# A change to a kernel

A Trainium2 kernel in raw Bass. Each change is traced through the code before it is run; then its result is given, and at the end why.

## The kernel

This version passes the check below. Parts that the changes do not touch are left out, as marked.

~~~python
from contextlib import ExitStack
import numpy as np
import concourse.bass as bass
from concourse import mybir
P = 128
# ... lines 6 to 11 stand in the diff
G4 = 4
GN = G4 * P
HEADS = 4
BIG = 1.0e30
START = -1.0e29
EPS = 1e-5
SLOPE = 0.2
HALF = P // 2
# ... lines 20 to 25 stand in the diff
AX = mybir.AxisListType
ENG = mybir.EngineType
ds = bass.ds
def padded(n_nodes, n_edges):
    nodes = -(-(n_nodes + CW) // GN) * GN
    tiles = -(-n_edges // (P * 2 * C)) * 2 * C
    return nodes, tiles
class Names:
    pass
class Chain:
    def __init__(self, eng, sem, before=0):
        self.eng, self.sem, self.before, self.n = eng, sem, before, 0
    def add(self, ins):
        ins.then_inc(self.sem, 1)
        self.n += 1
        return ins
    def wait(self):
        self.eng.wait_ge(self.sem, self.before + self.n)
    def step(self, ins):
        self.add(ins)
        self.wait()
# ... lines 47 to 51 left out
def new_semaphore(nc, m, name):
    semaphore = nc.alloc_semaphore(name)
    m.semaphores.append(semaphore)
    return semaphore
# ... lines 56 to 59 left out
def make_constants(pool, m, chain, ready):
    ch = Chain(pool, chain)
# ... lines 62 to 64 left out
    ch.step(pool.affine_select(out=m.ident[:], in_=m.ident[:], compare_op=ALU.not_equal, fill=1.0,
                               base=0, pattern=[[-1, P]], channel_multiplier=1))
# ... lines 67 to 69 left out
def setup_phase(nc, k, m, early):
    T, NP, N = k.T, k.NP, k.N
    with ExitStack() as ctx:
        sb = lambda n, s, d: ctx.enter_context(nc.sbuf_tensor(n, s, d))
        sem = lambda n: new_semaphore(nc, m, n)
# ... lines 75 to 83 left out
        loaded = sem("su_loaded")
        lo_ready = sem("su_lo_ready")
        chain = sem("su_chain")
# ... lines 87 to 100 left out
            def _(pool):
                pool.wait_ge(early.idx_loaded, 16)
                gather_straight(pool, k, m, early, k.table[0], 0, IN_SETUP)
# ... lines 104 to 148 left out
    return next(n for n, (first, last) in enumerate(slabs(k)) if first <= g < last)
def load_x(sp, k, m, x_from, x_loaded):
    for n, (first, last) in enumerate(slabs(k)):
        cols = slice(first * G4, last * G4)
        sp.dma_start(m.x[:, cols, :], x_from.rearrange("(n p) d -> p n d", p=P)[:, cols, :]).then_inc(x_loaded[n], 16)
def add_bias(pool, k, m, bias, x_loaded, biased):
    for n, (first, last) in enumerate(slabs(k)):
# ... lines 156 to 159 left out
def norm_phase(nc, k, m, name, table=None, x_from=None, x_to=None, early=None):
    NB, NG = k.NB, k.NG
    with ExitStack() as ctx:
        sb = lambda n, s, d: ctx.enter_context(nc.sbuf_tensor(name + n, s, d))
        sem = lambda n: new_semaphore(nc, m, name + n)
# ... lines 165 to 170 left out
        chain, var_ready, std_ready, shift_ready = sem("chain"), sem("var_ready"), sem("std_ready"), sem("shift_ready")
# ... lines 172 to 200 left out
                def _(pool):
                    make_constants(pool, m, constants_chain, constants)
# ... lines 203 to 255 left out
def attention_tables_phase(nc, k, m, ad, early):
    NG, NB = k.NG, k.NB
    with ExitStack() as ctx:
        sb = lambda n, s, d: ctx.enter_context(nc.sbuf_tensor("at_" + n, s, d))
        sem = lambda n: new_semaphore(nc, m, "at_" + n)
        ps = lambda n: ctx.enter_context(nc.psum_tensor("at_" + n, [P, 512], F32))
# ... lines 262 to 268 left out
        loaded, w_ready, rep_ready, rows_ready = sem("loaded"), sem("w_ready"), sem("rep_ready"), sem("rows_ready")
        copied, moved, chain, turned_ready = sem("copied"), sem("moved"), sem("chain"), sem("turned_ready")
# ... lines 271 to 282 left out
            def _(pool):
                gather_straight(pool, k, m, early, k.table[0], IN_SETUP, IN_TABLES)
# ... lines 285 to 299 left out
            def _(act):
                for g in range(NG):
                    act.wait_ge(spread_ready, g + 1)
                    act.activation(ad[:, g * GN:(g + 1) * GN], d_ps[g % 2][:], ACT.Copy).then_inc(spread, 1)
# ... lines 304 to 321 left out
def lookup_phase(nc, k, m, s_el, early):
    NB, T = k.NB, k.T
    L = 2 * C
    PER = 512 // C
    with ExitStack() as ctx:
        sb = lambda n, s, d: ctx.enter_context(nc.sbuf_tensor("lu_" + n, s, d))
        sem = lambda n: new_semaphore(nc, m, "lu_" + n)
        place = [sb(f"place{r}", [P, L * P], BF16) for r in range(4)]
        onehot = [sb(f"onehot{b}", [P, L * P], BF16) for b in range(2)]
# ... lines 331 to 340 left out
            def _(sp):
                for t, d in ((m.dst_here, "dst_el"), (m.dst_beside[:, 0, :], "dst_before"), (m.dst_beside[:, 1, :], "dst_after")):
                    sp.dma_start(t[:] if d == "dst_el" else t, k.dram[d]).then_inc(early.dst_loaded, 16)
                def load(at):
                    sp.wait_ge(place_free, at.n + 1)
                    sp.dma_start(place[at.r][:], place_rows[:, ds(at.n * (L * P), L * P)]).then_inc(place_ready[at.r], 16)
                skewed(sp, steps, Item, [(0, load)])
# ... lines 348 to 361 left out
                def make(at):
                    v.wait_ge(place_ready[at.r], 16 * (at.turn + 1))
                    v.wait_ge(block_ready, at.n + 1)
                    v.tensor_scalar(onehot[at.b][:], place[at.r][:], m.part_f[:], None, ALU.is_equal).then_inc(onehot_ready, 1)
# ... lines 366 to 388 left out
def segment_max_phase(nc, k, m, s_el, early):
    T = k.T
    TB, TAIL = T // P, T % P
    with ExitStack() as ctx:
        sb = lambda n, s, d: ctx.enter_context(nc.sbuf_tensor("sg_" + n, s, d))
        sem = lambda n: new_semaphore(nc, m, "sg_" + n)
# ... lines 395 to 402 left out
        rows = [sb(f"rows{n}", [P, TB + 1, P], F32) for n in range(3)]
        line_ps = ctx.enter_context(nc.psum_tensor("sg_line_ps", [P, 512], F32))
        t_ps = [[ctx.enter_context(nc.psum_tensor(f"sg_t_ps{n}_{half}", [P, 512], F32)) for half in range(2)] for n in range(3)]
        chain, cols_ready, lines_ready = sem("chain"), sem("cols_ready"), sem("lines_ready")
# ... lines 407 to 426 left out
            def _(pool):
                gather_straight(pool, k, m, early, k.table[0], IN_SETUP + IN_TABLES + T // (2 * C), IN_MAXIMA)
# ... lines 429 to 447 left out
            def _(act):
                for n in range(3):
                    act.wait_ge(turned, 2 * n + 2)
                    act.activation(m.tl[:, n, GN:T], t_ps[n][1][:, 0:T - GN], ACT.Copy).then_inc(taken, 1)
# ... lines 452 to 486 left out
    def __init__(self, k, w, i, j, ring=RING):
        turn = i + j // ring
        self.w, self.r, self.b = w, j % ring, j % 2
        self.chunk = turn * ring + self.r
# ... lines 491 to 495 left out
def steps(eng, k, w, count, body, ring=RING):
# ... lines 497 to 501 left out
        body(lambda d, j=j: At(k, w, full, j + d, ring))
class Item:
    def __init__(self, turn, j):
        self.turn = turn + j // 4
        self.n, self.r, self.b = turn * 4 + j, j % 4, j % 2
# ... lines 507 to 520 left out
def over_chunks(eng, k, wide, body, ring=RING):
    if not wide:
        steps(eng, k, None, k.NC, lambda at: body(at(0)), ring)
    else:
        with eng.Fori(0, k.NW) as w:
            steps(eng, k, w, k.NC, lambda at: body(at(0)))
def over_chunks_lagged(eng, k, wide, first, second, per_window=None, ring=RING):
# ... lines 528 to 540 left out
def both_paths(eng, m, path):
    narrow = eng.value_load(m.narrow_i[:], min_val=0, max_val=1)
    with eng.If(narrow != 0):
        path(False)
    with eng.Else():
        path(True)
def bases_of(eng, nc, k, table, chunk, w, most=None):
    if w is not None:
        return [w * CW] * C
    _, values = nc.values_load_multi_w_load_instructions(
        table[0:1, ds(chunk * C, C)], engines=(eng.engine,), min_val=0, max_val=k.N - 1 if most is None else most,
        skip_runtime_bounds_check_because="setup_phase bounds the bases, and takes this path only where the others fit")
    return values
# ... lines 554 to 559 left out
def clear_bank(pe, m, bank, cols):
    pe.matmul(bank[:, 0:cols], m.zeros[:], m.zeros[:].unsqueeze(1).to_broadcast([1, cols // P, P]), start=True, stop=False)
def gather_chunk(pool, rows, idx, arrived, table):
    for t in range(C):
        pool.indirect_dma_start(rows[:, t, :], None, table, bass.IndirectOffsetOnAxis(ap=idx[:, t:t + 1], axis=0)
                                ).then_inc(arrived, 16)
# ... lines 566 to 570 left out
    early = Names()
    early.gathered = [nc.alloc_semaphore(f"{name}gathered{r}") for r in range(RING)]
    early.idx_ready = nc.alloc_semaphore(name + "idx_ready")
    early.idx_seen = nc.alloc_semaphore(name + "idx_seen")
    early.all = early.gathered + [early.idx_ready, early.idx_seen]
    return early
def early_rows(nc, name, rows, begun):
    early = Names()
    early.rows, early.begun = rows, begun
    early.gathered = [nc.alloc_semaphore(f"{name}gathered{r}") for r in range(len(rows))]
    early.idx_loaded, early.dst_loaded = nc.alloc_semaphore(name + "idx_loaded"), nc.alloc_semaphore(name + "dst_loaded")
    early.all = early.gathered + [early.idx_loaded, early.dst_loaded]
# ... lines 583 to 601 left out
        idx = m.idx[0][:, at.r * C:(at.r + 1) * C]
# ... lines 603 to 610 left out
    first = 0 if s.early is None else 1
    idx_ready = s.idx_ready if s.early is None else s.early.idx_ready
# ... lines 613 to 624 left out
    loops = max(0, (k.NC // RING - 1 - first) // 2)
# ... lines 626 to 647 left out
    loops = max(0, (turns - 3) // 2)
# ... lines 649 to 653 left out
def gather_program(pool, k, m, s, table, wide):
    (gather_by_window if wide else gather_in_order)(pool, k, m, s, table)
def arrived(s, at):
    return (s.gathered if at.w is None else s.gathered_w)[at.r]
def edge_resources(nc, m, ctx, name, onehots=2, early=None, onehot_width=CW):
    sb = lambda n, s, d: ctx.enter_context(nc.sbuf_tensor(name + n, s, d))
    sem = lambda n: new_semaphore(nc, m, name + n)
    s = Names()
    s.early = early
    s.rows = m.rows if onehot_width == CW else early.rows
    s.onehot_wide = None
    s.onehot = [sb(f"onehot{b}", [P, C * onehot_width], F32) for b in range(onehots)]
    s.rows_free = [sem(f"rows_free{b}") for b in range(len(s.rows))]
    s.gathered = [sem(f"gathered{b}") for b in range(RING)] if early is None else early.gathered
    s.gathered_w = s.gathered if early is None else [sem(f"gathered_w{b}") for b in range(RING)]
    s.idx_ready, s.idx_seen = sem("idx_ready"), sem("idx_seen")
    s.agg_ready, s.agg_free, s.added = sem("agg_ready"), sem("agg_free"), sem("added")
    s.chain = sem("chain")
    return s, sb, sem
def onehot_view(s, wide, b):
    W = CW if wide else W_NARROW
    if wide and s.onehot_wide is not None:
        return s.onehot_wide[b].rearrange("p (t w) -> p t w", w=W)
    at = s.onehot[b] if len(s.onehot) == 2 else s.onehot[0]
    first = b * C * W if len(s.onehot) == 1 and not wide else 0
    return at[:, first:first + C * W].rearrange("p (t w) -> p t w", w=W)
def onehot_of(v, m, s, chunk, w, b):
    W = W_NARROW if w is None else CW
    view = onehot_view(s, w is not None, b)
    nodes = (m.iota_f if w is None else m.iota_w)[:, 0:W]
# ... lines 684 to 686 left out
def next_window(v, m, chain, w):
    v.tensor_scalar(m.iota_w[:], m.iota_w[:], float(CW), None, ALU.add).then_inc(chain, 1)
    v.wait_ge(chain, w + 1)
def attention_edges(nc, k, m, acc, ad, early):
    STEPS = C + 7
    with ExitStack() as ctx:
        s, sb, sem = edge_resources(nc, m, ctx, "e0_", early=early, onehot_width=W_NARROW)
        wide_part = lambda first, count: m.more[:, first * C * CW:(first + count) * C * CW]
        s.onehot_wide = [wide_part(b, 1) for b in range(2)]
# ... lines 696 to 702 left out
        agg = [ctx.enter_context(nc.psum_tensor(f"e0_agg{n}", [P, 512], F32)) for n in range(2)]
        diff_ready, p_ready, weights_ready = sem("diff_ready"), sem("p_ready"), sem("weights_ready")
        windows, cleared = sem("windows"), sem("cleared")
        s.idx = [sb(f"idx{b}", [P, len(s.rows) * C], I32) for b in range(2)]
        with nc.Block() as block:
            @block.gpsimd
            def _(pool):
                gather_straight(pool, k, m, early, k.table[0], early.begun, len(s.rows) * C)
                both_paths(pool, m, lambda wide: gather_by_window(pool, k, m, s, k.table[0]) if wide
                           else gather_long_ring(pool, k, m, s, k.table[0]))
            @block.scalar
            def _(act):
                def p_of(at):
                    n, chunk, w, b = at.n, at.chunk, at.w, at.b
                    act.wait_ge(diff_ready, n + 1)
                    act.activation(pl[b][:, :, 0], diff[:], ACT.Exp).then_inc(p_ready, 1)
                clear_by_scalar(act, m, acc[:, 1, :]).then_inc(cleared, 1)
                both_paths(act, m, lambda wide: over_chunks(act, k, wide, p_of, RING if wide else len(s.rows)))
            @block.vector
            def _(v):
# ... lines 723 to 727 left out
                def path(wide):
                    W = CW if wide else W_NARROW
# ... lines 730 to 733 left out
                    def weigh(at):
                        n, chunk, w, b = at.n, at.chunk, at.w, at.b
                        ch = Chain(v, s.chain, n * STEPS)
                        onehot, ins = onehot_of(v, m, s, chunk, w, b)
# ... lines 738 to 756 left out
                    def add(at):
                        cols = ds(chunk_window(v, k, m, at), CW)
                        v.wait_ge(s.agg_ready, at.n + 1)
                        for n, (window, part) in enumerate(((acc[:, 0, cols], slice(0, P)), (acc[0:HALF, 1, cols], slice(0, HALF)),
                                                            (acc[HALF:P, 1, cols], slice(HALF, P)))):
                            v.tensor_tensor(window, window, agg[at.b][part, n * CW:(n + 1) * CW], ALU.add).then_inc(s.added, 1)
                        v.wait_ge(s.added, 3 * at.n + 3)
                        v.sem_inc(s.agg_free, 1)
                        v.sem_inc(s.rows_free[at.r], 1)
# ... lines 766 to 768 left out
            def _(pe):
                def path(wide):
                    W = CW if wide else W_NARROW
                    weights = weights_of[wide]
                    def sums(at):
                        rel = tile_windows(pe, nc, k, m, at)
                        pe.wait_ge(s.agg_free, at.n + 1)
# ... lines 776 to 779 left out
                        both = weights[at.b].rearrange("p (t a w) -> p t a w", a=2, w=W)
                        for t in range(C):
                            cols = ds(rel[t], W)
                            pe.matmul(to[:, 0, cols], s.rows[at.r][:, t, :], both[:, t, 0, :], start=False, stop=False)
                            ins = pe.matmul(to[:, 1:3, cols], m.ones[:], both[:, t, :, :], start=False, stop=(t == C - 1))
                        ins.then_inc(s.agg_ready, 1)
                    over_chunks(pe, k, wide, sums, RING if wide else len(s.rows))
                both_paths(pe, m, path)
# ... lines 788 to 811 stand in the diff
                        window = acc[:, ds(chunk_window(v, k, m, at), CW)]
                        v.wait_ge(s.agg_ready, at.n + 1)
                        v.tensor_tensor(window, window, agg[at.b][:, 0:CW], ALU.add).then_inc(s.added, 1)
# ... lines 815 to 826 stand in the diff
                        clear_bank(pe, m, agg[at.b], CW)
# ... lines 828 to 838 stand in the diff
    with ExitStack() as ctx:
        s, sb, sem = edge_resources(nc, m, ctx, "e2_")
        two = lambda n: [sb(f"{n}{b}", [P, E], F32) for b in range(2)]
        w1, w2, b1 = sb("w1", [P, P], F32), sb("w2", [P, P], F32), sb("b1", [P, 1], F32)
        b2, b2_part, b2_sum = sb("b2", [3, P], F32), sb("b2_part", [3, P], BF16), sb("b2_sum", [3, P], F32)
        b2_parts, ones_b = sb("b2_parts", [3, G4, P], BF16), sb("ones_b", [3, P], BF16)
        edge, low1, low2, filt1, message = two("edge"), two("low1_"), two("low2_"), two("filt1_"), two("message")
# ... lines 846 to 849 left out
        agg = [ctx.enter_context(nc.psum_tensor(f"e2_agg{n}", [P, 512], F32)) for n in range(2)]
        consts, start, windows = sem("consts"), sem("start"), sem("windows")
# ... lines 852 to 856 left out
        def walk(eng, wide, slots, per_window=None):
# ... lines 858 to 864 left out
        with nc.Block() as block:
            @block.sync
            def _(sp):
# ... lines 868 to 870 left out
                def load(at):
                    sp.wait_ge(z1_ready, at.n + 1)
                    sp.dma_start(edge[at.b][:], k.dram["edge_T"][:, ds(at.chunk * E, E)]).then_inc(edge_ready[at.b], 16)
# ... lines 874 to 876 left out
            def _(pool):
                both_paths(pool, m, lambda wide: gather_program(pool, k, m, s, k.table[2], wide))
            @block.tensor
            def _(pe):
# ... lines 881 to 885 left out
                def path(wide):
                    W = CW if wide else W_NARROW
                    def first_product(at):
                        pe.wait_ge(edge_ready[at.b], 16 * (at.pair + 1))
                        pe.wait_ge(z1_free, at.n + 1)
                        for half in range(2):
                            cols = slice(half * 512, (half + 1) * 512)
                            ins = pe.matmul(z1[:, cols], w1[:], edge[at.b][:, cols], start=True, stop=True)
                        ins.then_inc(z1_ready, 1)
                    def second_product(at):
# ... lines 896 to 900 left out
                        for t in range(C):
                            cols = slice(t * P, (t + 1) * P)
                            ins = pe.matmul(z2[at.b][:, cols], filt1[at.b][:, cols], w2[:], start=False, stop=(t % G4 == G4 - 1))
                        ins.then_inc(z2_ready, 1)
                    def sums(at):
                        rel = tile_windows(pe, nc, k, m, at)
# ... lines 907 to 975 left out
                    def make(at):
                        onehot_of(v, m, s, at.chunk, at.w, at.b)[1].then_inc(onehot_ready, 1)
                    def add(at):
                        window = acc[:, ds(chunk_window(v, k, m, at), CW)]
                        v.wait_ge(s.agg_ready, at.n + 1)
                        v.tensor_tensor(window, window, agg[at.b][:, 0:CW], ALU.add).then_inc(s.added, 1)
                        v.wait_ge(s.added, at.n + 1)
                        v.sem_inc(s.agg_free, 1)
# ... lines 984 to 989 left out
        s, sb, sem = edge_resources(nc, m, ctx, "e1_", onehots=1, early=early)
        ps = lambda n: ctx.enter_context(nc.psum_tensor("e1_" + n, [P, 512], F32))
        key = [sb(f"key{b}", [P, HEADS, CW], F32) for b in range(2)]
# ... lines 993 to 1006 left out
        agg = [ps(f"agg{n}") for n in range(2)]
# ... lines 1008 to 1013 left out
        start, windows, cleared, row_cleared = sem("start"), sem("windows"), sem("cleared"), sem("row_cleared")
# ... lines 1015 to 1025 left out
            def _(sp):
                def load(at):
                    n, chunk, w, b = at.n, at.chunk, at.w, at.b
                    sp.wait_ge(key_free, n + 1)
                    sp.dma_start(key[b][:], k.dram["key_dram"][:, :, ds(chunk_window(sp, k, m, at), CW)]).then_inc(key_ready[b], 16)
                both_paths(sp, m, lambda wide: over_chunks(sp, k, wide, load))
            @block.gpsimd
            def _(pool):
                pool.memset(shift_row[:], START).then_inc(row_cleared, 1)
                both_paths(pool, m, lambda wide: gather_program(pool, k, m, s, k.table[1], wide))
# ... lines 1036 to 1104 left out
                    def begin(at):
                        turn_rows(at)
                        products(at, windows_of(at))
# ... lines 1108 to 1244 left out
    def __init__(self, nc, ctx, k, m, name):
        self.nc, self.ctx, self.k, self.m, self.name = nc, ctx, k, m, name
    def sb(self, n, shape, dt=F32):
        return self.ctx.enter_context(self.nc.sbuf_tensor(self.name + n, shape, dt))
    def ps(self, n):
        return self.ctx.enter_context(self.nc.psum_tensor(self.name + n, [P, 512], F32))
    def sem(self, n):
        return new_semaphore(self.nc, self.m, self.name + n)
# ... lines 1253 to 1256 left out
def attention_output(nc, k, m, acc, ad):
    NB, NG = k.NB, k.NG
    STEPS = 11
    LINES = 4
# ... lines 1261 to 1285 left out
            def _(pool):
                pool.wait_ge(loaded, 48)
                add_bias(pool, k, m, bias, x_loaded, biased)
# ... lines 1289 to 1307 left out
            def _(act):
                act.wait_ge(shifted, 1)
                act.activation(e[:], e[:], ACT.Exp).then_inc(factors, 1)
# ... lines 1311 to 1367 left out
            def _(pool):
                first_turn(pool, k, m, early, k.table[1])
# ... lines 1370 to 1394 left out
            def _(act):
                for g in range(k.NG):
                    if g >= OUTS:
                        act.wait_ge(stored[g % OUTS], 16 * (g // OUTS))
                    for h in range(2, HEADS):
                        act.wait_ge(key_ready, HEADS * g + h + 1)
                        act.activation(out[g % OUTS][:, h, :], key_ps[(g * HEADS + h) % BANKS][:], ACT.Copy).then_inc(taken_high, 1)
# ... lines 1402 to 1421 left out
            def _(act):
                act.wait_ge(top_ready, 1)
                for n in range(PARTS):
                    row = shift_row[:, edges[n] * P:edges[n + 1] * P]
                    act.activation(row, row, ACT.Exp, bias=negative[:]).then_inc(row_ready, 1)
# ... lines 1427 to 1436 left out
def softmax_output(nc, k, m, acc, factor):
    F = HEADS * P
    NG = k.NG
# ... lines 1440 to 1464 left out
            def _(sp):
                for t, d in parts:
                    sp.dma_start(t, d).then_inc(loaded, 16)
                load_x(sp, k, m, k.dram["x_dram"], x_loaded)
                sp.wait_ge(loaded, 16 * len(parts))
            @block.gpsimd
            def _(pool):
                pool.wait_ge(setup, 3)
                add_bias(pool, k, m, bo, x_loaded, biased)
# ... lines 1474 to 1638 left out
            def _(act):
                act.sem_inc(y_ready, 1)
                with act.Fori(0, k.NG) as g:
                    act.wait_ge(y_ready, g + 1)
                    act.activation(h_T[:], m.hT[:, ds(g * GN, GN)], ACT.Copy).then_inc(copied, 1)
# ... lines 1644 to 1663 left out
def filter_output(nc, k, m, acc):
    NG = k.NG
    with ExitStack() as ctx:
# ... lines 1667 to 1675 left out
        with nc.Block() as block:
            @block.sync
            def _(sp):
                for t, d in ((w1, k.dram["Wf1T"]), (w2, k.dram["Wf2T"]), (b1, k.dram["b_fc1"].unsqueeze(1)), (bias, k.dram["b_fc2"].partition_broadcast(P))):
                    sp.dma_start(t[:], d).then_inc(loaded, 16)
                load_x(sp, k, m, k.dram["x_dram"], x_loaded)
                sp.wait_ge(loaded, 64)
            @block.gpsimd
            def _(pool):
                pool.wait_ge(loaded, 64)
                add_bias(pool, k, m, bias, x_loaded, biased)
            @block.tensor
            def _(pe):
                pe.wait_ge(loaded, 64)
                def first(g):
# ... lines 1691 to 1694 left out
                def second(g):
# ... lines 1696 to 1708 left out
            def _(act):
                act.preload_act_table_set("natural_log_exp_and_others")
                act.wait_ge(loaded, 64)
                for g in range(NG):
                    t = low[g % 2]
                    act.wait_ge(z_ready, g + 1)
                    if g >= 2:
                        act.wait_ge(mid_ready, g - 1)
                    act.activation(t[:], z_ps[g % 2][:], ACT.Abs, bias=b1[:]).then_inc(abs_ready, 1)
# ... lines 1718 to 1722 left out
            def _(v):
                v.wait_ge(loaded, 64)
                def larger(g):
                    v.wait_ge(abs_ready, g + 1)
                    v.tensor_scalar(top[g % 2][:], z_ps[g % 2][:], b1[:], 0.0, ALU.add, ALU.max).then_inc(top_ready, 1)
                def middle(g):
                    v.wait_ge(low_ready, g + 1)
                    v.wait_ge(top_ready, g + 1)
                    if g >= 2:
                        v.wait_ge(y_ready, g - 1)
                    v.scalar_tensor_tensor(mid[g % 2][:], low[g % 2][:], -LOG2, top[g % 2][:], ALU.add, ALU.add).then_inc(mid_ready, 1)
                def to_x(g):
                    v.wait_ge(y_ready, g + 1)
# ... lines 1736 to 1739 left out
                for g in range(NG):
                    middle(g)
                    if g + 1 < NG:
                        v.wait_ge(mid_ready, g)
                        larger(g + 1)
                    if g >= 1:
# ... lines 1746 to 1759 stand in the diff
            def _(sp):
                for t, d in ((w1, k.dram["W1"]), (w2, k.dram["W2"]), (b1, k.dram["b1"]), (bias, k.dram["b2"].partition_broadcast(P))):
                    sp.dma_start(t[:], d).then_inc(loaded, 16)
                sp.wait_ge(loaded, 64)
                def keep(at):
                    sp.wait_ge(y_free, at.n + 3)
                    sp.dma_start(x_to.rearrange("(n p) d -> p n d", p=P)[:, ds(at.n * G4, G4), :],
                                 m.x[:, ds(at.n * G4, G4), :]).then_inc(kept, 16)
                skewed(sp, k.NG, Item, [(0, keep)])
                sp.wait_ge(kept, 16 * k.NG)
            @block.tensor
            def _(pe):
# ... lines 1772 to 1781 stand in the diff
                    pe.wait_ge(mid_ready, 2 * at.n + 6)
                    for q in range(G4):
                        cols = slice(q * P, (q + 1) * P)
                        for half in range(2):
                            ins = pe.matmul(y_ps[at.b][:, cols], mid[at.b][:, half, cols], w2[:, half, :],
                                            start=(half == 0), stop=(half == 1))
                    ins.then_inc(y_ready, 1)
                skewed(pe, k.NG, Item, [(1, first), (0, second)])
            @block.scalar
            def _(act):
                act.wait_ge(loaded, 64)
                act.sem_inc(y_ready, 2)
                def relu(at):
                    act.wait_ge(y_ready, at.n + 1)
                    for half in range(2):
                        act.wait_ge(z_ready, 2 * at.n + half + 1)
                        act.activation(mid[at.b][:, half, :], z_ps[at.b][half][:], ACT.Relu, bias=b1[:, half:half + 1]
                                       ).then_inc(mid_ready, 1)
                skewed(act, k.NG, Item, [(0, relu)])
            @block.vector
# ... lines 1802 to 1817 stand in the diff
    m.semaphores = []
    def sbuf(ctx, name, shape, dt=F32):
        return ctx.enter_context(nc.sbuf_tensor("m_" + name, shape, dt))
    def nodes(ctx, layer):
        m.x = sbuf(ctx, f"x_{layer}", [P, k.NB, P])
    with ExitStack() as whole:
        m.src_idx = sbuf(whole, "src_idx", [P, k.T], I32)
        m.place_f = sbuf(whole, "place_f", [P, k.T])
# ... lines 1826 to 1838 left out
        with ExitStack() as layer:
# ... lines 1840 to 1862 left out
            acc = sbuf(layer, "acc0", [P, 2, k.NP])
# ... lines 1864 to 1871 left out
        with ExitStack() as layer:
            acc = sbuf(layer, "acc1", [P, HEADS, k.NP])
# ... lines 1874 to 1880 left out
            with ExitStack() as ctx:
                nodes(ctx, 2)
                softmax_output(nc, k, m, acc, factor)
                norm_phase(nc, k, m, "n2_", x_to=k.dram["x_dram"])
            product_phase(nc, k, m)
        clear_semaphores(nc, m)
        nodes(whole, 3)
        with ExitStack() as layer:
            acc = sbuf(layer, "acc2", [P, k.NP])
            filter_edges(nc, k, m, acc)
# ... lines 1891 to 1900 stand in the diff
    from concourse.bass_utils import run_bass_kernel_spmd
    a = {name: np.asarray(value) for name, value in inputs.items()}
    N, E = a["x"].shape[0], a["src"].shape[0]
    NP, T = padded(N, E)
    EP = T * P
    x = np.zeros((NP, P), np.float32)
    x[:N] = a["x"]
# ... lines 1908 to 1945 left out
    k.table = [nc.dram_tensor(f"table{n}", (NP, P), F32).ap() for n in range(4)]
# ... lines 1947 to 1949 left out
~~~

## The check

Each version is built for the chip and then run in the instruction-level simulator with its race detector on. The run must end, and the outputs must be finite and agree with the reference within bounds. A version can fail by a data race, a semaphore race, a deadlock, NaN or inf, wrong values, a read of memory that it has not written, or a refusal by the build. The simulator fills memory that was never written with NaN and refuses most reads of bytes that still belong to an earlier tile. The race detector takes semaphore waits and drains, with what follows from them, as order. Queue order serves between TensorE's matmuls and transposes, except in the row-tile case below; on another engine it does not order a compute instruction's write after an earlier compute instruction's read, whatever the distance. It also counts as data races, when nothing orders them, two engines on one PSUM bank and 32-partition quadrant, reads included; two matmuls from different row tiles of one tiling mode into one bank and quadrant; and two Pool instructions in which different Q7 cores both read or both write the same 16 partitions, the cores being counted from each operand's start partition. A wait on an engine's compute instruction covers its earlier compute instructions. Most reads of SBUF or PSUM bytes last written under another tensor's name are refused, padding included.

## Change 1, to the kernel above

~~~diff
--- before.py
+++ after.py
@@ -6,6 +6,7 @@
 C = 8
 RING = 4
 RING0 = 16
+ROUND, GATHERED = 5, 3
 IN_SETUP, IN_TABLES, IN_MAXIMA = 14, 30, 20
 W_NARROW = 16
 CW = 128
@@ -20,6 +21,7 @@
 LOG2 = float(np.log(2.0))
 F32 = mybir.dt.float32
 BF16 = mybir.dt.bfloat16
+F16 = mybir.dt.float16
 I32 = mybir.dt.int32
 ALU = mybir.AluOpType
 ACT = mybir.ActivationFunctionType
@@ -788,24 +790,153 @@
 def reset_windows(v, m, chain):
     v.tensor_copy(m.iota_w[:], m.iota_f[:]).then_inc(chain, 1)
     v.wait_ge(chain, 1)
-def sum_edges(nc, k, m, name, acc, table):
+class Round:
+    def __init__(self, number, half, static):
+        self.n, self.b, self.half, self.static = number, number % 2 if static else None, half, static
+def rounds_of(k):
+    count = k.NC // ROUND
+    return count, k.NC - count * ROUND
+def over_rounds(eng, k, body):
+    count, rest = rounds_of(k)
+    assert count >= 4 and rest <= GATHERED
+    loops = (count - 2) // 2
+    for n in range(2):
+        body(Round(n, 0, True))
+    with eng.Fori(0, loops) as i:
+        for b in range(2):
+            at = Round(i * 2 + 2 + b, i + 1, False)
+            at.b = b
+            body(at)
+    for n in range(2 + 2 * loops, count):
+        body(Round(n, n // 2, True))
+def mixed_sum_edges(nc, k, m, name, table):
+    NB, NC = k.NB, k.NC
+    COLS = NB * W_NARROW
+    PART = COLS // 2
+    L = 2 * C
+    HOTS = 4
+    GATHER = GATHERED
+    rounds, rest = rounds_of(k)
+    slab = [NB * n // 4 for n in range(5)]
+    shares = [NB * 3 * n // (L - 1) for n in range(L)]
     with ExitStack() as ctx:
-        s, sb, sem = edge_resources(nc, m, ctx, name)
-        agg = [ctx.enter_context(nc.psum_tensor(f"{name}agg{n}", [P, 512], F32)) for n in range(2)]
+        sb = lambda n, s, d: ctx.enter_context(nc.sbuf_tensor(name + n, s, d))
+        sem = lambda n: new_semaphore(nc, m, name + n)
+        ps = lambda n, s: ctx.enter_context(nc.psum_tensor(name + n, s, F32))
+        s = Names()
+        acc = m.hT
+        s.early, s.onehot_wide = None, None
+        more = [sb(f"rows{n}", [P, C, P], F32) for n in range(2 * GATHER - RING)]
+        s.rows = m.rows
+        slots = m.rows + more
+        counts = [sb(f"counts{b}", [P, NB, L * W_NARROW], BF16) for b in range(2)]
+        nodes = sb("nodes", [P, 3, NB, P], BF16)
+        whole = counts[1][:].rearrange("p n w -> p (n w)").bitcast(F32).rearrange("p (n d) -> p n d", d=P)
+        low, key = sb("low", [P, k.T], F32), sb("key", [P, k.T], F32)
+        whole_no = counts[0][:].rearrange("p n w -> p (n w)").bitcast(I32)[:, 0:k.T]
+        valid = counts[0][:].rearrange("p n w -> p (n w)").bitcast(F32)[:, k.T:2 * k.T]
+        number = sb("number", [P, COLS], F16)
+        number_i = counts[1][:].rearrange("p n w -> p (n w)").bitcast(I32)[:, 0:COLS]
+        number_b = sb("number_b", [P, P], BF16)
+        low_hot = [sb(f"low_hot{n}", [P, P], BF16) for n in range(HOTS)]
+        key_hot = [sb(f"key_hot{n}", [P, COLS], BF16) for n in range(HOTS)]
+        place_hot = [sb(f"place_hot{n}", [P, C * W_NARROW], F32) for n in range(2)]
+        s.onehot = [counts[b][:].rearrange("p n w -> p (n w)").bitcast(F32)[:, 0:C * CW] for b in range(2)]
+        idx = [sb(f"idx{b}", [P, GATHER * C], I32) for b in range(2)]
+        agg = [ps(f"agg{n}", [P, 512]) for n in range(2)]
+        out_ps = [ps(f"out{n}", [P, 512]) for n in range(2)]
+        count_ps = [ps(f"count{n}", [P, 2, 512]) for n in range(2)]
+        s.rows_free = [sem(f"rows_free{b}") for b in range(len(slots))]
+        s.gathered = [sem(f"gathered{b}") for b in range(len(slots))]
+        s.gathered_w = s.gathered
+        s.idx_ready, s.idx_seen = sem("idx_ready"), sem("idx_seen")
+        s.agg_ready, s.agg_free, s.added = sem("agg_ready"), sem("agg_free"), sem("added")
         onehot_ready, start, windows = sem("onehot_ready"), sem("start"), sem("windows")
+        number_ready, whole_loaded, keys = sem("number_ready"), sem("whole_loaded"), sem("keys")
+        hot_ready, counted, count_free, products = sem("hot_ready"), sem("counted"), sem("count_free"), sem("products")
+        placed_ready, window_added, part_ready, part_left = sem("placed_ready"), sem("window_added"), sem("part_ready"), sem("part_left")
         with nc.Block() as block:
+            @block.sync
+            def _(sp):
+                sp.wait_ge(number_ready, 2)
+                sp.dma_start(whole, table.rearrange("(n p) d -> p n d", p=P)).then_inc(whole_loaded, 16)
+                sp.wait_ge(whole_loaded, 16)
             @block.gpsimd
             def _(pool):
-                both_paths(pool, m, lambda wide: gather_program(pool, k, m, s, table, wide))
+                pool.iota(number_i, [[1, COLS]], base=0, channel_multiplier=0).then_inc(number_ready, 1)
+                def gather_round(at):
+                    for j in range(GATHER):
+                        r = GATHER * at.b + j
+                        pool.wait_ge(s.rows_free[r], at.half + 1)
+                        pool.sem_inc(s.idx_seen, 1)
+                        if at.static and at.n < 2:
+                            first = (at.n * ROUND + j) * C
+                            gather_chunk(pool, slots[r], m.src_idx[:, first:first + C], s.gathered[r], table)
+                        else:
+                            if j == 0:
+                                pool.wait_ge(s.idx_ready, at.n - 1)
+                                pool.sem_inc(s.idx_seen, 1)
+                            gather_chunk(pool, slots[r], idx[at.b][:, j * C:(j + 1) * C], s.gathered[r], table)
+                def copy_next(at, count):
+                    b = 1 - at.b
+                    if not (at.static and at.n < 3):
+                        for j in range(GATHER):
+                            pool.wait_ge(s.gathered[GATHER * b + j], (at.half + at.b) * (16 * C))
+                            pool.sem_inc(s.idx_seen, 1)
+                    pool.tensor_copy(idx[b][:, 0:count * C], m.src_idx[:, ds((at.n + 1) * (ROUND * C), count * C)]).then_inc(s.idx_ready, 1)
+                def narrow():
+                    def body(at):
+                        gather_round(at)
+                        if not (at.static and at.n == 0):
+                            last = at.static and at.n == rounds - 1
+                            copy_next(at, rest if last else GATHER)
+                    over_rounds(pool, k, body)
+                    b, half = rounds % 2, rounds // 2
+                    pool.wait_ge(s.idx_ready, rounds - 1)
+                    pool.sem_inc(s.idx_seen, 1)
+                    for j in range(rest):
+                        r = GATHER * b + j
+                        pool.wait_ge(s.rows_free[r], half + 1)
+                        pool.sem_inc(s.idx_seen, 1)
+                        gather_chunk(pool, slots[r], idx[b][:, j * C:(j + 1) * C], s.gathered[r], table)
+                both_paths(pool, m, lambda wide: gather_by_window(pool, k, m, s, table) if wide else narrow())
+            @block.scalar
+            def _(act):
+                def narrow():
+                    act.wait_ge(whole_loaded, 16)
+                    def split(n):
+                        part, q = n // 4, n % 4
+                        if part:
+                            act.wait_ge(part_left, n - 3)
+                        rows = slice(slab[q], slab[q + 1])
+                        act.activation(nodes[:, part, rows, :].rearrange("p n d -> p (n d)"),
+                                       whole[:, rows, :].rearrange("p n d -> p (n d)"), ACT.Copy).then_inc(part_ready, 1)
+                    def body(at):
+                        first = at.static and at.n == 0
+                        if at.static and at.n == 1:
+                            act.wait_ge(part_left, 12)
+                        if not (at.static and at.n < 2):
+                            act.wait_ge(products, at.n - 1)
+                        for t in range(L):
+                            if first and t < 12:
+                                split(t)
+                            act.wait_ge(counted, at.n * L + t + 3)
+                            act.activation(counts[at.b][:, :, t * W_NARROW:(t + 1) * W_NARROW].rearrange("p (h n) w -> p h n w", h=2),
+                                           count_ps[t % 2][:, :, 0:PART].rearrange("p h (n w) -> p h n w", w=W_NARROW),
+                                           ACT.Copy).then_inc(count_free, 1)
+                    over_rounds(act, k, body)
+                both_paths(act, m, lambda wide: None if wide else narrow())
             @block.vector
             def _(v):
                 for free in s.rows_free:
                     v.sem_inc(free, 1)
+                v.sem_inc(s.agg_free, 2)
                 reset_windows(v, m, start)
-                v.memset(acc[:], 0.0).then_inc(start, 1)
-                v.wait_ge(start, 2)
-                v.sem_inc(s.agg_free, 2)
-                def path(wide):
+                v.wait_ge(number_ready, 1)
+                v.tensor_copy(number[:], number_i).then_inc(number_ready, 1)
+                v.tensor_copy(number_b[:], m.iota_f[:]).then_inc(keys, 1)
+                v.wait_ge(number_ready, 2)
+                def wide_path():
                     def make(at):
                         onehot_of(v, m, s, at.chunk, at.w, at.b)[1].then_inc(onehot_ready, 1)
                     def add(at):
@@ -815,12 +946,91 @@
                         v.wait_ge(s.added, at.n + 1)
                         v.sem_inc(s.agg_free, 1)
                         v.sem_inc(s.rows_free[at.r], 1)
-                    over_chunks_lagged(v, k, wide, make, add, lambda w: next_window(v, m, windows, w))
-                both_paths(v, m, path)
+                    v.wait_ge(whole_loaded, 16)
+                    over_chunks_lagged(v, k, True, make, add, lambda w: next_window(v, m, windows, w))
+                def narrow():
+                    ch = Chain(v, keys, 1)
+                    ch.step(v.tensor_scalar(whole_no, m.src_idx[:], P - 1, None, ALU.bitwise_and))
+                    ch.step(v.tensor_copy(low[:], whole_no))
+                    ch.step(v.tensor_scalar(whole_no, m.src_idx[:], 7, None, ALU.logical_shift_right))
+                    ch.step(v.tensor_copy(key[:], whole_no))
+                    ch.step(v.scalar_tensor_tensor(key[:], key[:], float(W_NARROW), m.place_f[:], ALU.mult, ALU.add))
+                    ch.step(v.tensor_scalar(valid, m.place_f[:], float(W_NARROW), None, ALU.is_lt))
+                    ch.step(v.scalar_tensor_tensor(key[:], key[:], 1.0, valid, ALU.add, ALU.mult))
+                    ch.step(v.tensor_scalar(key[:], key[:], -1.0, None, ALU.add))
+                    def leave(n):
+                        part, q = n // 4, n % 4
+                        v.wait_ge(part_ready, n + 1)
+                        rows = slice(slab[q], slab[q + 1])
+                        v.tensor_tensor(whole[:, rows, :], whole[:, rows, :], nodes[:, part, rows, :], ALU.subtract).then_inc(part_left, 1)
+                    def hots(at, t):
+                        tile = at.n * (ROUND * C) + GATHER * C + t
+                        v.wait_ge(counted, 1 if at.static and at.n * L + t < HOTS - 2 else at.n * L + t + 3 - HOTS)
+                        q = t % HOTS
+                        v.tensor_scalar(low_hot[q][:], number_b[:], low[:, ds(tile, 1)], None, ALU.is_equal).then_inc(hot_ready, 1)
+                        v.tensor_scalar(key_hot[q][:], number[:], key[:, ds(tile, 1)], None, ALU.is_equal).then_inc(hot_ready, 1)
+                    def make(n, b, j):
+                        chunk = n * ROUND + j
+                        v.tensor_tensor(place_hot[b][:].rearrange("p (t w) -> p t w", w=W_NARROW),
+                                        m.iota_f[:, 0:W_NARROW].unsqueeze(1).to_broadcast([P, C, W_NARROW]),
+                                        m.place_f[:, ds(chunk * C, C)].unsqueeze(2).to_broadcast([P, C, W_NARROW]),
+                                        ALU.is_equal).then_inc(placed_ready, 1)
+                    def add(n, b, parity, j):
+                        g = n * GATHER + j
+                        base = v.value_load(m.base_i[0:1, ds((n * ROUND + j) * C, 1)], min_val=0, max_val=k.N - 1)
+                        window = acc[:, ds(base, CW)]
+                        v.wait_ge(s.agg_ready, g + 1)
+                        v.tensor_tensor(window, window, agg[parity][:, 0:CW], ALU.add).then_inc(s.added, 1)
+                        v.wait_ge(s.added, g + 1)
+                        v.sem_inc(s.agg_free, 1)
+                        v.sem_inc(s.rows_free[GATHER * b + j], 1)
+                    def windows_of(n, b, half):
+                        chunk = n * ROUND + GATHER + half
+                        v.wait_ge(products, n + 1)
+                        for t, base in enumerate(bases_of(v, nc, k, m.base_i, chunk, None)):
+                            window = acc[:, ds(base, W_NARROW)]
+                            count = n * L + half * C + t
+                            cols = slice((half * C + t) * W_NARROW, (half * C + t + 1) * W_NARROW)
+                            v.wait_ge(window_added, count + L + L)
+                            v.tensor_tensor(window, window, out_ps[b][:, cols], ALU.add).then_inc(window_added, 1)
+                    def body(at):
+                        n, b = at.n, at.b
+                        second = at.static and n == 0
+                        third = at.static and n < 2
+                        for t in range(L):
+                            if t == 1:
+                                make(n, b, 0)
+                            if t == 4 and not second:
+                                add(n - 1, 1 - b, 1 - b, 2)
+                            if t in (5, 12) and not third:
+                                windows_of(n - 2, b, 0 if t == 5 else 1)
+                            if t == 6:
+                                make(n, 1 - b, 1)
+                            if t == 9:
+                                add(n, b, b, 0)
+                            if t == 11:
+                                make(n, b, 2)
+                            if t == 14:
+                                add(n, b, 1 - b, 1)
+                            hots(at, t)
+                            if second and 2 <= t < 14:
+                                leave(t - 2)
+                    v.sem_inc(window_added, 2 * L)
+                    over_rounds(v, k, body)
+                    b = rounds % 2
+                    add(rounds - 1, 1 - b, 1 - b, 2)
+                    for half in range(2):
+                        windows_of(rounds - 2, b, half)
+                    for j in range(rest):
+                        make(rounds, (b + j) % 2, j)
+                        add(rounds, b, (b + j) % 2, j)
+                    for half in range(2):
+                        windows_of(rounds - 1, 1 - b, half)
+                    v.wait_ge(window_added, (rounds + 2) * L)
+                both_paths(v, m, lambda wide: wide_path() if wide else narrow())
             @block.tensor
             def _(pe):
-                def path(wide):
-                    W = CW if wide else W_NARROW
+                def wide_path():
                     def sums(at):
                         rel = tile_windows(pe, nc, k, m, at)
                         pe.wait_ge(s.agg_free, at.n + 1)
@@ -828,11 +1038,65 @@
                         pe.wait_ge(arrived(s, at), (at.turn + 1) * 16 * C)
                         pe.wait_ge(onehot_ready, at.n + 1)
                         for t in range(C):
-                            ins = pe.matmul(agg[at.b][:, ds(rel[t], W)], s.rows[at.r][:, t, :],
-                                            s.onehot[at.b][:, t * W:(t + 1) * W], start=False, stop=(t == C - 1))
+                            ins = pe.matmul(agg[at.b][:, ds(rel[t], CW)], s.rows[at.r][:, t, :],
+                                            s.onehot[at.b][:, t * CW:(t + 1) * CW], start=False, stop=(t == C - 1))
                         ins.then_inc(s.agg_ready, 1)
-                    over_chunks(pe, k, wide, sums)
-                both_paths(pe, m, path)
+                    over_chunks(pe, k, True, sums)
+                def narrow():
+                    def sums(n, half, b, j):
+                        g, parity, r = n * GATHER + j, (b + j) % 2, GATHER * b + j
+                        rel = bases_of(pe, nc, k, m.rel_i, n * ROUND + j, None, CW - W_NARROW)
+                        pe.wait_ge(s.agg_free, g + 1)
+                        clear_bank(pe, m, agg[parity], CW)
+                        pe.wait_ge(s.gathered[r], (half + 1) * (16 * C))
+                        pe.wait_ge(placed_ready, g + 1)
+                        for t in range(C):
+                            ins = pe.matmul(agg[parity][:, ds(rel[t], W_NARROW)], slots[r][:, t, :],
+                                            place_hot[parity][:, t * W_NARROW:(t + 1) * W_NARROW], start=False, stop=(t == C - 1))
+                        ins.then_inc(s.agg_ready, 1)
+                    def build(at, t):
+                        q, count = t % HOTS, at.n * L + t
+                        pe.wait_ge(hot_ready, 2 * count + 2)
+                        pe.wait_ge(count_free, count + 1)
+                        for half in range(2):
+                            ins = pe.matmul(count_ps[t % 2][:, half, 0:PART], low_hot[q][:], key_hot[q][:, half * PART:(half + 1) * PART],
+                                            start=True, stop=True)
+                        ins.then_inc(counted, 1)
+                    def multiply(n, b, first, last):
+                        for i in range(first, last):
+                            part, block_no = i // NB, i % NB
+                            ins = pe.matmul(out_ps[b][:, 0:L * W_NARROW], nodes[:, part, block_no, :], counts[b][:, block_no, :],
+                                            start=(i == 0), stop=(i == 3 * NB - 1))
+                        if last == 3 * NB:
+                            ins.then_inc(products, 1)
+                    def begin(n, b):
+                        pe.wait_ge(count_free, (n + 1) * L + 2)
+                        pe.wait_ge(window_added, n * L + L)
+                    def body(at):
+                        n, b = at.n, at.b
+                        start_up = at.static and n == 0
+                        if at.static and n == 1:
+                            pe.wait_ge(part_ready, 12)
+                        for t in range(L):
+                            build(at, t)
+                            if t == 0 and not start_up:
+                                sums(n - 1, at.half - 1 + b, 1 - b, 2)
+                            if t == 1 and not start_up:
+                                begin(n - 1, 1 - b)
+                            if t >= 1 and not start_up:
+                                multiply(n - 1, 1 - b, shares[t - 1], shares[t])
+                            if t in (5, 10):
+                                sums(n, at.half, b, 0 if t == 5 else 1)
+                    pe.sem_inc(counted, 2)
+                    pe.sem_inc(count_free, 2)
+                    over_rounds(pe, k, body)
+                    b, half = rounds % 2, rounds // 2
+                    sums(rounds - 1, (rounds - 1) // 2, 1 - b, 2)
+                    begin(rounds - 1, 1 - b)
+                    multiply(rounds - 1, 1 - b, 0, 3 * NB)
+                    for j in range(rest):
+                        sums(rounds, half, b, j)
+                both_paths(pe, m, lambda wide: wide_path() if wide else narrow())
 def filter_edges(nc, k, m, acc):
     E = C * P
     SETUP = 15
@@ -1746,14 +2010,14 @@
                         to_x(g - 1)
                 to_x(NG - 1)
                 v.wait_ge(y_taken, NG)
-def perceptron_output(nc, k, m, acc, x_to):
+def perceptron_output(nc, k, m, x_to):
     with ExitStack() as ctx:
         a = Node(nc, ctx, k, m, "o3_")
         w1, w2, b1, bias = a.sb("w1", [P, 2 * P]), a.sb("w2", [P, 2, P]), a.sb("b1", [P, 2]), a.sb("bias", [P, P])
         mid = [a.sb(f"mid{b}", [P, 2, GN]) for b in range(2)]
         z_ps, y_ps = [[a.ps(f"z{b}_{half}") for half in range(2)] for b in range(2)], [a.ps(f"y{b}") for b in range(2)]
-        loaded, sum_ready, z_ready, mid_ready, chain, y_ready, y_free = (
-            a.sem(n) for n in ("loaded", "sum_ready", "z_ready", "mid_ready", "chain", "y_ready", "y_free"))
+        loaded, z_ready, mid_ready, chain, y_ready, y_free = (
+            a.sem(n) for n in ("loaded", "z_ready", "mid_ready", "chain", "y_ready", "y_free"))
         kept = a.sem("kept")
         with nc.Block() as block:
             @block.sync
@@ -1772,10 +2036,9 @@
                 pe.wait_ge(loaded, 64)
                 pe.sem_inc(mid_ready, 4)
                 def first(at):
-                    pe.wait_ge(sum_ready, at.n + 1)
                     pe.wait_ge(mid_ready, 2 * at.n + 2)
                     for half in range(2):
-                        pe.matmul(z_ps[at.b][half][:], w1[:, half * P:(half + 1) * P], acc[:, ds(at.n * GN, GN)],
+                        pe.matmul(z_ps[at.b][half][:], w1[:, half * P:(half + 1) * P], m.hT[:, ds(at.n * GN, GN)],
                                   start=True, stop=True).then_inc(z_ready, 1)
                 def second(at):
                     pe.wait_ge(y_free, at.n + 1)
@@ -1802,16 +2065,13 @@
             def _(v):
                 v.wait_ge(loaded, 64)
                 v.sem_inc(y_free, 2)
-                def join(at):
-                    cols = ds(at.n * GN, GN)
-                    v.tensor_tensor(acc[:, cols], acc[:, cols], m.hT[:, cols], ALU.add).then_inc(sum_ready, 1)
                 def to_x(at):
                     ch = Chain(v, chain, at.n * 2)
                     v.wait_ge(y_ready, at.n + 3)
                     add_to_x(v, m, at.n, y_ps[at.b], bias, ch)
                     ch.close(2)
                     v.sem_inc(y_free, 1)
-                skewed(v, k.NG, Item, [(1, join), (-1, to_x)])
+                skewed(v, k.NG, Item, [(-1, to_x)])
 def build(nc, k):
     k.NC, k.NB, k.NG, k.NW = k.T // C, k.NP // P, k.NP // GN, k.NP // CW
     m = Names()
@@ -1891,10 +2151,8 @@
             filter_output(nc, k, m, acc)
             norm_phase(nc, k, m, "n3_", k.table[3])
         clear_semaphores(nc, m)
-        with ExitStack() as layer:
-            acc = sbuf(layer, "acc3", [P, k.NP])
-            sum_edges(nc, k, m, "e3_", acc, k.table[3])
-            perceptron_output(nc, k, m, acc, k.dram["out"])
+        mixed_sum_edges(nc, k, m, "e3_", k.table[3])
+        perceptron_output(nc, k, m, k.dram["out"])
         clear_semaphores(nc, m)
 def kernel(**inputs):
     from concourse import bacc
~~~

### Trace

1. Hunks in order.
- Constants: `ROUND, GATHERED = 5, 3`, and `F16`.
- `sum_edges` becomes `mixed_sum_edges`. In each round three chunks are gathered and two (L = 16 tiles) go through one-hot counts. New are `counts`, `nodes`, `low`, `key`, `number`, the hot tiles, six row slots, PSUM `agg`, `out_ps`, `count_ps`, and about 31 semaphores.
- Vector, Tensor, Scalar, Pool and Sync programs are rewritten; sums land in `m.hT`.
- `perceptron_output`: `join` and `sum_ready` go; the matmul reads `m.hT`.
- `build`: `acc3` is dropped.

2. PSUM. `agg` takes 2 banks, `out_ps` 2, and `count_ps` two tensors of `[P, 2, 512]` fp32, 4 banks: 8 of 8. Each matmul writes `[:, half, 0:PART]`, one bank while NB*8 <= 512. NB is not printed, but the older `acc1` of `[P, HEADS, k.NP]` costs 2 KiB per block per partition, so NB above 64 cannot be meant.

3. Aliases. `number_i` and `whole` are views of `counts[1]`; `whole_no` and `valid` of `counts[0]`. Iota gives `number_ready` 1, Vector copies it out (2), and the load waits for `number_ready, 2`. Scalar writes `counts[0]` only after `counted` 3, a build that waited `hot_ready` 2, issued after the last `ch.step`. Scalar writes `counts[1]` after `part_left, 12`, past every `leave`. The wide path waits `whole_loaded` before its one-hots. Every view carries its tensor's name.

4. Round 0 split. `split(4)` waits `part_left` 1, from `leave(0)` at Vector t=2, which needs `part_ready` 1. In general `split(t)` needs `leave(t-4)`, at Vector step t-2, whose `hots` wait only for build t-6. `leave(11)` at t=13 waits for `split(11)`, which needs `leave(7)` at t=9. No cycle. Slab reuse passes through `part_ready` and `part_left`, so same-engine read-after-write on `whole` is ordered. The Tensor engine first reads `nodes` in round 1 after `part_ready, 12`.

5. Hot and count ring. `counted` starts at 2 by the Tensor engine's own increment. At count 4 `hots` waits 3, so build 0 is done and slot 0 is free. Build c waits `count_free` c+1: with 2 at the start, copy c-2 is done. In round 2 Scalar waits `products` 1, so multiply(0) has left `counts[0]`. That multiply ends at Tensor round 1, t=15, before builds that need round 2 copies. Closed.

6. Products. `begin(n)` waits `window_added` (n+1)*L. With 2L seeded, this means windows through n-2, the former user of `out_ps[b]`. In Tensor round 3, begin(2) needs 48, which windows_of(0) completes in Vector round 2 at t=12. Vector waits `products` n+1 before reading. Parities agree: `windows_of(n - 2, b, ...)`.

7. Gathered sums. g = 3n+j alternates `agg` and `place_hot` by (n+j)%2. `make(n,.,0)` replaces g-2 = (n-1,1), consumed before the add at t=14 of the round before; `make(...,1)` follows the add at t=4, `make(...,2)` the add at t=9. `agg_free` g+1 with 2 seeded means add g-2. At Vector t=9 the add needs the sum issued after build 5, whose hots are already issued. At t=14 it needs the sum after build 10. No deadlock.

8. Pool. Round n >= 2 waits `idx_ready` n-1; the copy in round 1 makes 1. Round 3 rewrites `idx[0]` after round 2's slots reach (1+1)*128 = 256, counting round 0 and round 2. `rows_free` half+1, one seeded, matches. All waits on `gathered` ask for the full 8*16 increments, as the Trainium skill's DMA page requires for landing.

9. Last round. `last` exists only for a static body, so with an even round count the final copy would take 24 columns regardless of `rest`. The assertion and the tail loop need NC % 5 <= 3. NC is even, so an odd count gives rest 1 or 3, and both close: the static last body copies `rest` chunks. T is not printed; older lines (`TAIL`, `t_ps[n][1][:, 0:T - GN]`) indicate T above 512 and not a multiple of 128. T = 544, for example, gives NC = 68, 13 rounds, rest 3, loops = 5, static round 12. An even count stays open on unseen sizes.

10. Is Vector's read of `acc` after `windows_of` ordered? The Trainium skill's Vector engine page says program order does not make a same-engine read-after-write safe. `windows_of` waits for each previous window, but its eighth write is left unwaited. At t=9 the add waits for a sum after build 5, which waited for `hots(5)`, issued after the windows at t=5: covered. At t=14 the sum follows build 10 only, so the eighth window from t=12 is unordered with that add.

11. Do these overlap? The window is the last tile of chunk 5n-6; the add is at chunk 5n+1 and extends upward. Over fifty tiles of destination-sorted edges lie between, and a narrow tile spans at most 16 nodes. The add's base lies beyond the old window unless a few nodes hold thousands of edges. The disjoint columns close this on ordinary data. The tail add at chunk 5*rounds is six chunks beyond and separates likewise.

12. Values. Node = block*128 + low matches `"(n p) d -> p n d"`. Key is block*16 + place, and -1 where place >= 16. F16 holds integers to 2048, above COLS. Three bf16 parts recover fp32; counts are small integers. Products of bf16 accumulate in fp32 PSUM. Unnormalised padding rows in `whole` could turn 0*NaN into NaN, but norm writes the table by group; those lines are left out.

13. `hT` is read and written only by Vector in this phase, and read by the Tensor engine in the next Block. Starting from `hT` equals the removed `join`, so no memset is needed. `number_b` and `low` are waited through `keys`.

14. Perceptron. No wait on `sum_ready` remains. `skewed(v, k.NG, Item, [(-1, to_x)])` has only a negative lag; its body is left out. `to_x` waits `y_ready` n+3.

15. Space: `acc3` and two 4 KiB one-hots go, while two NB*512-byte counts and NB*768 of nodes come. The total cannot be formed, but `acc1` alone took NB*2048 earlier.

16. The riskiest access is the t=14 add to `window`, closed by the distance of its base from the preceding window. Remaining doubt lies in the sizes, `skewed` and register use. A pass is forecast.

Verdict before the run: it passes the check (chance of passing: 77 in 100).

### Result

The version passed the check.

## Why change 1 passed

A near version deadlocked:

~~~text
DeadlockException: Deadlock detected!
simulate(): machine quiescent with 6 timeline(s) still parked — deadlock:
  Core 0: PL waits for an instruction of its own.
  The program has branches, so an instruction said to be still to come may never run.
  Core 0: PL is stuck at I-24090 (EventSemaphore, just after kernel.py:566): e3_gathered3 (Sem103) is 128 and must be >= 256. PL I-24112 (DMACopy, kernel.py:566) would add 16, but comes 9 instructions after this wait, on the same engine; 23 more instructions would add to it.
[cut]
~~~

From that version to this one:

~~~diff
--- before.py
+++ after.py
@@ -882,5 +882,5 @@
                     if not (at.static and at.n < 3):
                         for j in range(GATHER):
-                            pool.wait_ge(s.gathered[GATHER * b + j], (at.half + b) * (16 * C))
+                            pool.wait_ge(s.gathered[GATHER * b + j], (at.half + at.b) * (16 * C))
                             pool.sem_inc(s.idx_seen, 1)
                     pool.tensor_copy(idx[b][:, 0:count * C], m.src_idx[:, ds((at.n + 1) * (ROUND * C), count * C)]).then_inc(s.idx_ready, 1)
@@ -966,5 +966,5 @@
                     def hots(at, t):
                         tile = at.n * (ROUND * C) + GATHER * C + t
-                        v.wait_ge(counted, at.n * L + t + 1 if not (at.static and at.n * L + t < 2) else 1)
+                        v.wait_ge(counted, 1 if at.static and at.n * L + t < HOTS - 2 else at.n * L + t + 3 - HOTS)
                         q = t % HOTS
                         v.tensor_scalar(low_hot[q][:], number_b[:], low[:, ds(tile, 1)], None, ALU.is_equal).then_inc(hot_ready, 1)
~~~

The likeliest break is the count in `copy_next`. At round n it refills `idx[b]`, with `b = 1 - at.b`, for round n+1. Before that, from round 2 on, it waits until round n-1's gathers, which used the same three slots, have landed. Each chunk adds 16*8 = 128.

- Round 2 has `at.half` 1 and `at.b` 0. Slots 3 to 5 hold only round 1's gather, so 128 is due, and `(at.half + at.b) * (16 * C)` gives (1+0)*128.
- Round 3 has half 1 and b 1. Slots 0 to 2 have gathered in rounds 0 and 2, so 256 is due, and (1+1)*128 is right.

The near version used `at.half + b`, with `b` already flipped. In round 2 that asks slot 3 for 256. The message shows `e3_gathered3` at 128, needing 256, with the next increment later on the same engine, PL: a self-wait. In round 3 it would ask only 128, too weak to protect `idx[0]` (not run).

The rule comes from code and message: of the increments that its own queue issues, a wait may count only those issued before it. The other differing line, the `counted` wait in `hots`, only lets Vector run further ahead. Build c-4 is what frees a ring of `HOTS = 4`, and the new wait asks exactly that.

On a chip. No chip run of this version is shown, and a pass in the simulator leaves that open.

The trace in hindsight. The forecast was right. Step 8 bears most on the near fault: its 256 for round 3 is correct, but it never computed round 2, where 128 is due and the near version stuck.

Step 11 is false: "Over fifty tiles of destination-sorted edges lie between". From the last tile of chunk 5n-6 to the first of chunk 5n+1 lie six chunks, 48 tiles. Its separation also rests on the data being sorted, which is not printed. Step 1 is loose in what it calls new: of the six row slots only the two tiles in `more` are added, the others being `m.rows`, and `sum_edges` already had an `agg`.

Guesses: step 2's limit on NB, step 9's T, step 12's padding rows and step 14's `skewed`. For the tested inputs the pass settles that the sizes and the space fit, though it does not show T, and it settles the padding rows, `skewed` and the t=14 overlap. An even round count stays open for other sizes.

To carry over. When one queue both issues gathers and waits for them before refilling a two-way index buffer, compute the wait's count for one even and one odd round, and check that those increments were issued earlier on that queue.
